# A change to a kernel

A Trainium2 kernel in raw Bass. Each change is traced through the code before it is run; then its result is given, and at the end why.

## The inputs

From the reference program:

~~~python
kernel_name = 'mk_gnn_resnorm_d2_gnn_r32_d7d7f8'
~~~

The reference program's inputs, by name, type and shape:

~~~text
x: float32 [3125, 256]
src: int32 [50000]
dst: int32 [50000]
L0_gnn_W0: float32 [256, 512]
L0_gnn_b0: float32 [256]
L0_gnn_W1: float32 [256, 512]
L0_gnn_b1: float32 [256]
L1_gnn_W_self: float32 [256, 256]
L1_gnn_W_neigh: float32 [256, 256]
~~~

## The kernel

This version passes the check below. Parts that the changes do not touch are left out, as marked.

~~~python
from contextlib import ExitStack
import concourse.bass as bass
from concourse import mybir
N, E, F = 3125, 50000, 256
P = 125
NT = N // P
CH = E // P
SLAB = N + 3
G = 4
# ... lines 10 to 17 stand in the diff
DQ = 4
DR = (NT + DQ - 1) // DQ
BT = 5
NB = NT // BT
# ... lines 22 to 25 left out
ROUND = 12582912.0
TG = [7, 6, 6, 6]
TG0 = [0, 7, 13, 19]
F32, F16, I32 = mybir.dt.float32, mybir.dt.float16, mybir.dt.int32
ALU = mybir.AluOpType
ACT = mybir.ActivationFunctionType
X = mybir.AxisListType.X
ds = bass.ds
def gnn(nc, x, src, dst, w0, b0, w1, b1, wself, wneigh, out):
    ctx = ExitStack()
    with ctx:
        sem_names = set()
        def sem(name):
            assert name not in sem_names
            sem_names.add(name)
            return ctx.enter_context(nc.semaphore(name))
# ... lines 42 to 56 left out
        identf = keep("identf", [128, 128], F32)
        ident16 = keep("ident16", [P, P], F16)
        sel8 = keep("sel8", [P, 9, 8], F16)
        scales = keep("scales", [128, 6], F32)
# ... lines 61 to 63 left out
        epsb = keep("epsb", [P, 1], F32)
        xs32 = xs[:, :, :].bitcast(F32)
        shared_at = keep.at
# ... lines 67 to 84 stand in the diff
        edges_i = pre("edges_i", [EG, 2, EQ, P], I32)
        edges_f = pre("edges_f", [EG, 2, EQ, P], F32)
# ... lines 87 to 114 stand in the diff
        bcol = pre("bcol", [128, 2], F32)
        junk = pre("junk", [128, 2 * F], F32)
        stat = pre("stat", [128, 8], F32)
        stat_r = pre("stat_r", [8, 2], F32)
        sv = pre("sv", [1, 2, 8], F32)
        sw = pre("sw", [1, 16], F32)
        svi = pre("svi", [1, 8], I32)
        sbits = pre("sbits", [1, 8], I32)
        srow = pre("srow", [1, 6], F32)
# ... lines 124 to 144 left out
        h1_dram = nc.dram_tensor("h1_dram", (NT, P, F), F32).ap()
        parts_dram = [nc.dram_tensor(f"parts_dram{i}", (NT, P, 2 * F), F16).ap() for i in range(2)]
        z_dram = nc.dram_tensor("z_dram", (NT, P, F), F32).ap()
# ... lines 148 to 154 stand in the diff
        dense = [bank[5], bank[6]]
        const_ready = sem("const_ready")
        src_loaded, dst_loaded = sem("src_loaded"), sem("dst_loaded")
        x_loaded, w_loaded, wn_loaded, b_loaded = sem("x_loaded"), sem("w_loaded"), sem("wn_loaded"), sem("b_loaded")
        edge_keys, win_lims, lims_rows = sem("edge_keys"), sem("win_lims"), sem("lims_rows")
        keys_t, lims_b, rows_t = sem("keys_t"), sem("lims_b"), sem("rows_t")
        diag_ready = sem("diag_ready")
        wt_psum, wt_copied, wt_stored = sem("wt_psum"), sem("wt_copied"), sem("wt_stored")
# ... lines 163 to 170 stand in the diff
        slab_stored = [sem("slab_stored0"), sem("slab_stored1")]
        x_split, x_parts, stats3 = sem("x_split"), sem("x_parts"), sem("stats3")
        deg_done, rdeg_ready = sem("deg_done"), sem("rdeg_ready")
        agg_done, agg_copied = sem("agg_done"), sem("agg_copied")
        tp_done, tp_copied = sem("tp_done"), sem("tp_copied")
        mm_done, bank_read, c_read = sem("mm_done"), sem("bank_read"), sem("c_read")
        eye_added, deg_read = sem("eye_added"), sem("deg_read")
# ... lines 178 to 191 left out
        dve_step, act_step, pool_step = sem("dve_step"), sem("act_step"), sem("pool_step")
# ... lines 193 to 200 left out
        def free_at(Q, i):
            return Q if i == 0 else Q - 1
# ... lines 203 to 216 stand in the diff
            def store_slab(t, par):
                sp.wait_ge(win_free, WT * t + WT + 2)
                sp.dma_start(c_dram[ds(t, 1), :, :].rearrange("o p n -> (o p) n"),
# ... lines 220 to 323 left out
            for i in range(BT):
                sp.wait_ge(o_stored[i], 16 * NB)
# ... lines 326 to 331 stand in the diff
                           allow_small_or_imprecise_dtypes=True).then_inc(const_ready, 1)
            nc.gpsimd.iota(inc_f[:, :], [[1, CH]], base=1, channel_multiplier=0,
                           allow_small_or_imprecise_dtypes=True).then_inc(const_ready, 1)
            nc.gpsimd.iota(rev_f[:, :], [[-1, CH]], base=CH, channel_multiplier=0,
                           allow_small_or_imprecise_dtypes=True).then_inc(const_ready, 1)
            nc.gpsimd.iota(wcol[:, :], [[0, 1]], base=0, channel_multiplier=1,
                           allow_small_or_imprecise_dtypes=True).then_inc(const_ready, 1)
            nc.gpsimd.memset(identf[:, :], 0.0).then_inc(pool_step, 1)
            nc.gpsimd.memset(ident16[:, :], 0.0).then_inc(pool_step, 1)
            nc.gpsimd.memset(sel8[:, :, :], 0.0).then_inc(pool_step, 1)
            for i in range(2):
# ... lines 343 to 349 stand in the diff
            nc.gpsimd.memset(epsb[:, :], EPS).then_inc(const_ready, 1)
            nc.gpsimd.memset(key_t[:, CH:CH + G], -1.0).then_inc(const_ready, 1)
            nc.gpsimd.memset(srcp_t[:, CH:CH + G], 0.0).then_inc(const_ready, 1)
            nc.gpsimd.memset(stat[:, :], 0.0).then_inc(const_ready, 1)
            pool.wait_ge(pool_step, 3)
            nc.gpsimd.affine_select(out=sel8[:, :, :], in_=sel8[:, :, :], compare_op=ALU.not_equal, fill=1.0, base=0,
                                    pattern=[[1, 9], [-1, 8]], channel_multiplier=0).then_inc(const_ready, 1)
# ... lines 357 to 360 left out
            with pool.Fori(0, NT) as t:
# ... lines 362 to 364 left out
                nc.gpsimd.tensor_tensor(xparts[:, 0:F], xs32[:, ds(t, 1), :].rearrange("p o f -> p (o f)"),
                                        scales[0:P, 0:1].broadcast_to([P, F]), ALU.mult).then_inc(pool_step, 1)
# ... lines 367 to 370 left out
                pool.sem_inc(x_parts, 1)
                nc.gpsimd.tensor_copy(xs[:, ds(t, 1), :].rearrange("p o f -> p (o f)"), xparts[:, :]
# ... lines 373 to 379 stand in the diff
            def step(ins):
                done[0] += 1
# ... lines 382 to 508 stand in the diff
                off = woff[:, ds(w, 1)]
                with dve.Fori(g0, g1) as j:
                    chunk = nc.s_assert_within((j - g0) * G + first, 0, CH,
# ... lines 512 to 521 stand in the diff
            step(v.reciprocal(rdeg_dst[:, :], rdeg_dst[:, :]))
            step(v.tensor_scalar(rdeg_dst[:, :], rdeg_dst[:, :], scales[0:P, 5:6], None, ALU.mult))
            dve.wait_ge(deg_summed, 1)
            v.tensor_copy(deg_rows[:, :], bank[7][0:8, 0:DQ * P]).then_inc(deg_copied, 1)
# ... lines 526 to 546 left out
            def block1(n, out):
                for i in range(BT):
                    T = n * BT + i
# ... lines 550 to 631 left out
            with dve.Fori(0, NB) as g:
                for i in range(BT):
                    T = g * BT + i
# ... lines 635 to 650 left out
                    dve.wait_ge(dve_step, base + 4)
                    dve.wait_ge(o_stored[i], g * 16)
                    v.tensor_scalar(xy[0][:, i, :], zt, mv[i % 2][:, 0:1], sd[i % 2][:, 1:2],
                                    ALU.subtract, ALU.mult).then_inc(o_ready, 1)
                    dve.wait_ge(o_ready, T + 1)
                    dve.sem_inc(n3_read, 1)
# ... lines 657 to 662 stand in the diff
                a.activation(junk[:, :], w_nat[:, 0, h, :], ACT.Abs, accum_out=stat[:, 1 + h:2 + h]
                             ).then_inc(act_step, 1)
                act.wait_ge(act_step, h + 1)
            act.sem_inc(act_sums, 1)
            for l in range(2):
                for h in range(2):
                    act.wait_ge(wt_psum, 2 * l + h + 1)
                    b = bank[6 + h]
                    a.activation(w_t[:, l, :, h * 128:(h + 1) * 128],
# ... lines 672 to 680 stand in the diff
                    act.wait_ge(win_done, w + 3)
                else:
                    g1 = act.value_load(table[0:1, 1, ds(w + 1, 1)], min_val=0, max_val=NW * CH)
                    act.wait_ge(jobs_done, g1 * G + G)
# ... lines 685 to 692 left out
            def tr_copy(t):
                for g in range(4):
                    act.wait_ge(tr_done, 4 * t + g + 1)
                    a.activation(ct[:, ds(t, 1), TG0[g] * P:(TG0[g] + TG[g]) * P].rearrange("p o (b s) -> p (o b) s", s=P),
                                 tr16[g % 2][0:P, 0:TG[g], 0:P], ACT.Copy,
                                 accum_out=deg_part[:, ds(t, 1), g:g + 1].rearrange("p o g -> p (o g)")
                                 ).then_inc(tr_free, 1)
# ... lines 700 to 705 stand in the diff
                        win_copy(tt, par, 0, quick)
# ... lines 707 to 716 stand in the diff
            act.wait_ge(slab_stored[0], 16 * 13)
            act.wait_ge(slab_stored[1], 16 * 12)
# ... lines 719 to 782 left out
            with act.Fori(0, NB) as g:
                for i in range(BT):
                    act.wait_ge(var3, g * BT + i + 1)
                    a.activation(sd[i % 2][:, 0:1], mv[i % 2][:, 1:2], ACT.Sqrt, bias=epsb[:, :]).then_inc(sd3, 1)
# ... lines 787 to 838 stand in the diff
                pe_kw = dict(start=start, stop=stop, skip_group_check=True)
                mm(bank[2 * q][0:P, 0:B0W * W], src_hot[k][:, 0:P], key_hot[k][:, 0:B0W * W], **pe_kw)
                mm(bank[2 * q + 1][0:P, 0:(NT - B0W) * W], src_hot[k][:, 0:P], key_hot[k][:, B0W * W:KEY], **pe_kw
                   ).then_inc(jobs_done, 1)
            def quick_window(t, par, u):
# ... lines 844 to 867 left out
            def transposes(t, par):
                pe.wait_ge(win_free, WT * t + WT + 2)
                for g in range(4):
                    pe.wait_ge(tr_free, 4 * t + g + 1)
                    for i in range(TG[g]):
                        last = nc.tensor.transpose(tr16[g % 2][:, i, 0:P],
                                                   slab[par][:, (TG0[g] + i) * P:(TG0[g] + i) * P + 128], ident16[:, :])
                    last.then_inc(tr_done, 1)
            def degree_sums(t, end=False):
                pe.wait_ge(tr_free, 4 * t + 6)
                for j in range(DR):
                    wd = min(DQ, NT - DQ * j) * P
                    rhs = ct[:, ds(t, 1), j * DQ * P:j * DQ * P + wd].rearrange("p o f -> p (o f)")
# ... lines 881 to 889 stand in the diff
                        one_window(tt, par, 0)
                        transposes(tt - 1, 1 - par)
                        for u in range(1, WT):
# ... lines 893 to 903 stand in the diff
            pe.wait_ge(deg_copied, 1)
            for g in range(DQ):
                last = nc.tensor.transpose(bank[7][0:P, g * 8:(g + 1) * 8], deg_rows[:, g * P:(g + 1) * P],
                                           identf[0:8, 0:8])
            last.then_inc(deg_done, 1)
# ... lines 909 to 1021 left out
            for g0, g1, s in ((1, 3, c_loaded[1]), (3, NB, c_loaded[2])):
                pe.wait_ge(s, 32)
                with pe.Fori(g0, g1) as g:
                    for i in range(BT):
                        T = g * BT + i
# ... lines 1027 to 1044 left out
~~~

## The check

Each version is built for the chip and then run in the instruction-level simulator with its race detector on. The run must end, and the outputs must be finite and agree with the reference within bounds. A version can fail by a data race, a semaphore race, a deadlock, NaN or inf, wrong values, a read of memory that it has not written, or a refusal by the build. The simulator fills memory that was never written with NaN and refuses most reads of bytes that still belong to an earlier tile.

## Change 1, to the kernel above

~~~diff
--- before.py
+++ after.py
@@ -10,8 +10,11 @@
 W = 25
 WT = P // W
 NW = N // W
-S = 5
-SH = 63
+S = 4
+J = S + 1
+XC = [0, 9, 17, 25]
+SHIFTS = [64, 32, 16]
+PACK = 128
 KEY = NT * W
 B0W = 13
 EQ, EG = 4, CH // 4
@@ -67,18 +70,19 @@
         bld = Arena(shared_at, nc.sbuf_usable_end)
         slab = [bld(f"slab{i}", [P, SLAB], F16) for i in range(2)]
         slab3 = [t[:, 0:N].rearrange("p (b d) -> p b d", d=P) for t in slab]
-        src_hot2 = [bld(f"src_hot{i}", [P, S, 128], F16) for i in range(2)]
-        key_hot2 = [bld(f"key_hot{i}", [P, S, KEY], F16) for i in range(2)]
-        src_hot = [src_hot2[0][:, k, :] for k in range(G)]
-        key_hot = [key_hot2[0][:, k, :] for k in range(G)]
-        job_key = bld("job_key", [P, NW, S], F32)
-        job_src = bld("job_src", [P, NW, S], F32)
-        iota16 = bld("iota16", [P, KEY], F16)
+        src_hot2 = [bld(f"src_hot{i}", [128, S, 128], F16) for i in range(2)]
+        key_hot2 = [bld(f"key_hot{i}", [128, S, KEY], F16) for i in range(2)]
+        src_hot = [src_hot2[0][0:P, k, :] for k in range(G)]
+        key_hot = [key_hot2[0][0:P, k, :] for k in range(G)]
+        job_key = bld("job_key", [128, S, NW], F32)
+        job_src = bld("job_src", [128, S, NW], F32)
+        iota16 = bld("iota16", [128, KEY], F16)
         key_t = bld("key_t", [P, CH + G], F32)
         srcp_t = bld("srcp_t", [P, CH + G], F32)
         deg_rows = bld("deg_rows", [8, DQ * P], F32)
         woff = bld("woff", [P, NW], F32)
-        table = bld("table", [1, 3, 128], I32)
+        table = bld("table", [1, 2, 128], I32)
+        matched = bld("matched", [1, 1], I32)
         xscaled = bld("xscaled", [P, F], F32)
         xparts = bld("xparts", [P, 2 * F], F16)
         pre = Arena(ct_at, ct_at + NT * N * 2)
@@ -87,28 +91,37 @@
         hi_f = pre("hi_f", [EG, 2, EQ, P], F32)
         srcp = pre("srcp", [EG, EQ, P], F32)
         key = pre("key", [EG, EQ, P], F32)
-        jcol = pre("jcol", [EG, EQ, P], F32)
         wlim = pre("wlim", [EG, 2, EQ], F32)
         onesq = pre("onesq", [P, P], F32)
-        gather_k = [pre(f"gather_k{i}", [EG, EQ, P], F16) for i in range(3)]
+        onesf = pre("onesf", [1, 128], F32)
+        ones_h = pre("ones_h", [EG, EG], F16)
+        before = pre("before", [EG, EQ, NW], F16)
+        firsts = pre("firsts", [EG, NW], F32)
+        win_row = pre("win_row", [EG, NW], F32)
+        slot_no = pre("slot_no", [EG, J, NW], F32)
         chunk_no = pre("chunk_no", [EG, EQ], F32)
-        slot_no = pre("slot_no", [EG, NW, S], F32)
-        onesf = pre("onesf", [1, 128], F32)
-        fdiag = pre("fdiag", [P, NW], F32)
-        firsts = pre("firsts", [EG, NW], F32)
-        want = pre("want", [EG, NW, S], F32)
-        pick = pre("pick", [EG, EQ, NW, S], F16)
-        jwin = pre("jwin", [P, NW, S], F32)
+        want = pre("want", [EG, J, NW], F32)
+        pick = pre("pick", [EG, EQ, J, NW], F32)
+        packed = pre("packed", [EG, EQ, P], F32)
+        row = [pre(f"row{i}", [P, J * P], F32) for i in range(2)]
+        row_a = pre("row_a", [P, J * P], F32)
+        row_key = pre("row_key", [P, S * 128], F32)
+        row_col = pre("row_col", [P, S * 128], F32)
+        row_src = pre("row_src", [P, S * 128], F32)
+        wstart = pre("wstart", [P, 1], F32)
+        wfirst = pre("wfirst", [P, 1], F32)
+        bits = pre("bits", [P, 16], F32)
         wdiag = pre("wdiag", [EG, 2, EQ, EG], F32)
         inc_f = pre("inc_f", [P, CH], F32)
         rev_f = pre("rev_f", [P, CH], F32)
         wcol = pre("wcol", [P, 1], F32)
+        xmax = pre("xmax", [P, 4], F32)
         cover = pre("cover", [P, CH], F32)
         cover2 = pre("cover2", [P, CH], F32)
         cover3 = pre("cover3", [P, CH], F32)
         cover4 = pre("cover4", [P, CH], F32)
         lim = pre("lim", [P, 8], F32)
-        rows = pre("rows", [1, 5, 128], F32)
+        rows = pre("rows", [1, 4, 128], F32)
         w_nat = pre("w_nat", [128, 2, 2, 2 * F], F32)
         w_t = pre("w_t", [128, 2, 4, F], F32)
         wn_nat = pre("wn_nat", [128, 2, F], F32)
@@ -148,7 +161,6 @@
         x_t = x.rearrange("(t p) f -> t p f", p=P)
         out_t = out.rearrange("(t p) f -> t p f", p=P)
         bank = [ctx.enter_context(nc.psum_tensor(f"bank{i}", [128, 512], F32)) for i in range(8)]
-        pick_bank = [[bank[0], bank[1]], [bank[2], bank[3]], [bank[4], bank[5]]]
         tr16 = [bank[4 + i][:, :].bitcast(F16).rearrange("p (k c) -> p k c", c=128) for i in range(2)]
         agg = [[bank[0], bank[1]], [bank[2], bank[3]]]
         tp = [bank[i][:, 0:2 * P].rearrange("p (c n) -> p c n", c=2) for i in (4, 7)]
@@ -163,8 +175,10 @@
         stat_ready, stat_psum, stat_red, stat_row = sem("stat_ready"), sem("stat_psum"), sem("stat_red"), sem("stat_row")
         scale_row, scale_psum, scale_ready = sem("scale_row"), sem("scale_psum"), sem("scale_ready")
         table_ready, act_sums = sem("table_ready"), sem("act_sums")
-        first_rows, picked, job_table = sem("first_rows"), sem("picked"), sem("job_table")
-        firsts_b, fdiag_ready = sem("firsts_b"), sem("fdiag_ready")
+        before_ready, firsts_b, pick_ready, picked = sem("before_ready"), sem("firsts_b"), sem("pick_ready"), sem("picked")
+        row_copied, cols_ready, cols_t, cols_copied = sem("row_copied"), sem("cols_ready"), sem("cols_t"), sem("cols_copied")
+        count_ready, counted, matched_ready = sem("count_ready"), sem("counted"), sem("matched_ready")
+        slow_step, win_rows, bound_step = sem("slow_step"), sem("win_rows"), sem("bound_step")
         win_hot, win_done, deg_summed, deg_copied = sem("win_hot"), sem("win_done"), sem("deg_summed"), sem("deg_copied")
         hot_ready, jobs_done = sem("hot_ready"), sem("jobs_done")
         win_free, tr_done, tr_free = sem("win_free"), sem("tr_done"), sem("tr_free")
@@ -203,14 +217,14 @@
         block = ctx.enter_context(nc.Block())
         @block.sync
         def _(sp):
+            sp.dma_start(edges_i[:, 1], dst.rearrange("(g q p) -> q g p", g=EQ, p=P)).then_inc(dst_loaded, 16)
             sp.dma_start(edges_i[:, 0], src.rearrange("(g q p) -> q g p", g=EQ, p=P)).then_inc(src_loaded, 16)
-            sp.dma_start(edges_i[:, 1], dst.rearrange("(g q p) -> q g p", g=EQ, p=P)).then_inc(dst_loaded, 16)
+            sp.dma_start(xs32[:, :, :], x.rearrange("(t p) f -> p t f", p=P)).then_inc(x_loaded, 16)
             sp.dma_start(w_nat[:, 0], w0.rearrange("(h p) k -> p h k", p=128)).then_inc(w_loaded, 16)
             sp.dma_start(w_nat[:, 1], w1.rearrange("(h p) k -> p h k", p=128)).then_inc(w_loaded, 16)
             sp.dma_start(wn_nat[:, :, :], wneigh.rearrange("(h p) k -> p h k", p=128)).then_inc(wn_loaded, 16)
             sp.dma_start(bcol[:, :], b0.rearrange("(h p) -> p h", p=128),
                          allow_slow_non_contiguous=True).then_inc(b_loaded, 16)
-            sp.dma_start(xs32[:, :, :], x.rearrange("(t p) f -> p t f", p=P)).then_inc(x_loaded, 16)
             sp.wait_ge(wt_copied, 4)
             sp.dma_start(wt_dram.rearrange("l p f -> p l f"), w_t[:, :, :, :].rearrange("p l c f -> p l (c f)")
                          ).then_inc(wt_stored, 16)
@@ -326,6 +340,9 @@
             sp.wait_ge(wt_stored, 16)
         @block.gpsimd
         def _(pool):
+            nc.gpsimd.iota(win_row[:, :], [[1, NW]], base=0, channel_multiplier=0,
+                           allow_small_or_imprecise_dtypes=True).then_inc(win_rows, 1)
+            nc.gpsimd.memset(ones_h[:, :], 1.0).then_inc(win_rows, 1)
             nc.gpsimd.iota(iota16[:, :], [[1, KEY]], base=0, channel_multiplier=0,
                            allow_small_or_imprecise_dtypes=True).then_inc(const_ready, 1)
             nc.gpsimd.iota(woff[:, :], [[KEY, NW]], base=0, channel_multiplier=0,
@@ -343,7 +360,11 @@
                 nc.gpsimd.memset(slab[i][:, N:SLAB], 0.0).then_inc(const_ready, 1)
             nc.gpsimd.iota(chunk_no[:, :], [[EG, EQ]], base=0, channel_multiplier=1,
                            allow_small_or_imprecise_dtypes=True).then_inc(const_ready, 1)
-            nc.gpsimd.iota(slot_no[:, :, :], [[0, NW], [1, S]], base=0, channel_multiplier=0,
+            nc.gpsimd.iota(slot_no[:, :, :], [[1, J], [0, NW]], base=0, channel_multiplier=0,
+                           allow_small_or_imprecise_dtypes=True).then_inc(const_ready, 1)
+            nc.gpsimd.iota(wstart[:, :], [[0, 1]], base=PACK, channel_multiplier=KEY * PACK,
+                           allow_small_or_imprecise_dtypes=True).then_inc(const_ready, 1)
+            nc.gpsimd.iota(wfirst[:, :], [[0, 1]], base=-1, channel_multiplier=-KEY,
                            allow_small_or_imprecise_dtypes=True).then_inc(const_ready, 1)
             nc.gpsimd.memset(onesf[:, :], 1.0).then_inc(const_ready, 1)
             nc.gpsimd.memset(onesq[:, :], 1.0).then_inc(const_ready, 1)
@@ -373,7 +394,7 @@
                                       ).then_inc(x_split, 1)
                 pool.wait_ge(x_split, t + 1)
                 pool.sem_inc(x_parts, 1)
-        NCONST = 18
+        NCONST = 20
         @block.vector
         def _(dve):
             done = [0]
@@ -382,127 +403,153 @@
                 ins.then_inc(dve_step, 1)
                 dve.wait_ge(dve_step, done[0])
             v = nc.vector
-            for j, (s, size) in enumerate(((src_loaded, P), (dst_loaded, W))):
-                dve.wait_ge(s, 16)
+            def whole_part(j, size):
                 step(v.tensor_copy(edges_f[:, j], edges_i[:, j]))
                 step(v.tensor_scalar(hi_f[:, j], edges_f[:, j], 1.0 / size, 0.5 / size - 0.5, ALU.mult, ALU.add))
                 step(v.tensor_scalar(hi_f[:, j], hi_f[:, j], ROUND, -ROUND, ALU.add, ALU.add))
+            dve.wait_ge(dst_loaded, 16)
+            whole_part(1, W)
+            step(v.tensor_reduce(wlim[:, 1, :], hi_f[:, 1], X, ALU.max))
+            dve.wait_ge(win_rows, 2)
+            for g in range(EQ):
+                last = v.tensor_scalar(before[:, g, :], win_row[:, :], wlim[:, 1, g:g + 1], None, ALU.is_gt)
+            last.then_inc(before_ready, 1)
+            dve.wait_ge(src_loaded, 16)
+            whole_part(0, P)
+            step(v.scalar_tensor_tensor(key[:, :, :], hi_f[:, 1], float(KEY - W), edges_f[:, 1], ALU.mult, ALU.add))
             v.scalar_tensor_tensor(srcp[:, :, :], hi_f[:, 0], -float(P), edges_f[:, 0], ALU.mult, ALU.add
                                    ).then_inc(edge_keys, 1)
-            step(v.scalar_tensor_tensor(key[:, :, :], hi_f[:, 1], float(KEY - W), edges_f[:, 1], ALU.mult, ALU.add))
             v.scalar_tensor_tensor(key[:, :, :], hi_f[:, 0], float(W), key[:, :, :], ALU.mult, ALU.add
                                    ).then_inc(edge_keys, 1)
-            v.tensor_copy(gather_k[0][:, :, :], hi_f[:, 1]).then_inc(edge_keys, 1)
-            step(v.scalar_tensor_tensor(jcol[:, :, :], hi_f[:, 1], -float(W), edges_f[:, 1], ALU.mult, ALU.add))
-            step(v.scalar_tensor_tensor(jcol[:, :, :], hi_f[:, 0], float(W), jcol[:, :, :], ALU.mult, ALU.add))
-            v.tensor_scalar(gather_k[1][:, :, :], jcol[:, :, :], 1.0, None, ALU.add).then_inc(edge_keys, 1)
-            v.tensor_copy(gather_k[2][:, :, :], srcp[:, :, :]).then_inc(edge_keys, 1)
-            step(v.tensor_reduce(wlim[:, 0, :], hi_f[:, 1], X, ALU.min))
-            step(v.tensor_reduce(wlim[:, 1, :], hi_f[:, 1], X, ALU.max))
+            dve.wait_ge(edge_keys, 2)
+            step(v.tensor_scalar(packed[:, :, :], key[:, :, :], 1.0, float(PACK), ALU.add, ALU.mult))
+            v.tensor_tensor(packed[:, :, :], packed[:, :, :], srcp[:, :, :], ALU.add).then_inc(pick_ready, 1)
             dve.wait_ge(const_ready, NCONST)
-            for j in range(2):
-                for g in range(EQ):
-                    last = v.tensor_scalar(wdiag[:, j, g, :], identf[0:EG, 0:EG], wlim[:, j, g:g + 1], None, ALU.mult)
-            last.then_inc(diag_ready, 1)
-            dve.wait_ge(keys_t, 1)
-            v.tensor_copy(srcp_t[:, 0:CH], bank[0][0:P, 0:CH]).then_inc(dve_step, 1)
-            done[0] += 1
-            step(v.tensor_copy(key_t[:, 0:CH], bank[1][0:P, 0:CH]))
-            dve.wait_ge(lims_b, 1)
-            step(v.tensor_scalar(cover[:, :], bank[2][0:P, 0:CH], wcol[:, :], None, ALU.is_le))
-            step(v.scalar_tensor_tensor(cover2[:, :], bank[3][0:P, 0:CH], wcol[:, :], cover[:, :], ALU.is_ge, ALU.mult))
-            step(v.tensor_tensor(cover3[:, :], cover2[:, :], rev_f[:, :], ALU.mult))
-            step(v.tensor_tensor(cover4[:, :], cover2[:, :], inc_f[:, :], ALU.mult))
-            step(v.tensor_reduce(lim[:, 0:1], cover3[:, :], X, ALU.max))
-            step(v.tensor_reduce(lim[:, 1:2], cover4[:, :], X, ALU.max))
-            step(v.tensor_scalar(lim[:, 2:3], lim[:, 0:1], -1.0, float(CH), ALU.mult, ALU.add))
-            v.tensor_scalar(fdiag[:, :], identf[0:P, 0:NW], lim[:, 2:3], None, ALU.mult).then_inc(fdiag_ready, 1)
-            step(v.tensor_tensor(lim[:, 3:4], lim[:, 1:2], lim[:, 2:3], ALU.subtract))
-            step(v.tensor_scalar(lim[:, 4:5], lim[:, 3:4], 1.0 / G, (G - 1.0) / G + 0.5 / G - 0.5, ALU.mult, ALU.add))
-            step(v.tensor_scalar(lim[:, 5:6], lim[:, 4:5], ROUND, -ROUND, ALU.add, ALU.add))
-            v.tensor_scalar(lim[:, 6:7], lim[:, 5:6], 1.0, None, ALU.max).then_inc(win_lims, 1)
-            dve.wait_ge(rows_t, 1)
-            step(v.memset(rows[:, :, :], 0.0))
-            step(v.memset(rows[:, 3, :], 1.0))
-            step(v.tensor_copy(rows[:, 0, 0:NW], bank[4][0:1, 0:NW]))
-            step(v.tensor_copy(rows[:, 2, 0:NW], bank[4][0:1, 128:128 + NW]))
-            step(v.tensor_reduce(rows[:, 4, 0:1], bank[4][0:1, 256:256 + NW], X, ALU.max))
-            step(v.tensor_tensor_scan(rows[:, 1, 1:NW + 1], rows[:, 3, 0:NW], rows[:, 2, 0:NW], 0.0, ALU.mult, ALU.add))
-            step(v.tensor_copy(table[:, 0:2, :], rows[:, 0:2, :]))
-            v.tensor_copy(table[:, 2, 0:1], rows[:, 4, 0:1]).then_inc(table_ready, 1)
             dve.wait_ge(firsts_b, 1)
-            step(v.tensor_copy(firsts[:, :], bank[5][0:EG, 0:NW]))
+            step(v.tensor_copy(firsts[:, :], bank[0][0:EG, 0:NW]))
             step(v.tensor_tensor(want[:, :, :], slot_no[:, :, :],
-                                 firsts[:, :].rearrange("p (w o) -> p w o", o=1).broadcast_to([EG, NW, S]), ALU.add))
+                                 firsts[:, :].rearrange("p (o w) -> p o w", o=1).broadcast_to([EG, J, NW]), ALU.add))
             for g in range(EQ):
-                last = v.tensor_scalar(pick[:, g, :, :], want[:, :, :], chunk_no[:, g:g + 1], None, ALU.is_equal)
-            last.then_inc(first_rows, 1)
-            dve.wait_ge(picked, 1)
-            for h, (w0_, w1_) in enumerate(((0, SH), (SH, NW))):
-                n = (w1_ - w0_) * S
-                v.tensor_copy(jwin[:, w0_:w1_, :].rearrange("p w s -> p (w s)"), pick_bank[0][h][0:P, 0:n]
-                              ).then_inc(dve_step, 1)
-                v.tensor_copy(job_src[:, w0_:w1_, :].rearrange("p w s -> p (w s)"), pick_bank[2][h][0:P, 0:n]
-                              ).then_inc(dve_step, 1)
+                v.tensor_scalar(pick[:, g, :, :], want[:, :, :], chunk_no[:, g:g + 1], None, ALU.is_equal
+                                ).then_inc(pick_ready, 1)
+            dve.wait_ge(x_loaded, 16)
+            for c in range(2):
+                v.tensor_reduce(xmax[:, c:c + 1], xs32[:, XC[c]:XC[c + 1], :].rearrange("p t f -> p (t f)"), X, ALU.max,
+                                apply_absolute_value=True).then_inc(stat_ready, 1)
+            dve.wait_ge(row_copied, 1)
+            step(v.tensor_scalar(row_a[:, 0:P], row[0][:, 0:P], wstart[:, :], None, ALU.is_lt))
+            step(v.tensor_reduce(bits[:, 0:1], row_a[:, 0:P], X, ALU.add))
+            dve.wait_ge(row_copied, 2)
+            for k, d in enumerate(SHIFTS):
+                c = 4 * k
+                v.tensor_scalar(bits[:, c + 1:c + 2], bits[:, c:c + 1], d - 0.5, None, ALU.is_gt).then_inc(dve_step, 1)
+                v.tensor_scalar(bits[:, c + 2:c + 3], bits[:, c:c + 1], d - 0.5, None, ALU.is_lt).then_inc(dve_step, 1)
                 done[0] += 2
-            dve.wait_ge(dve_step, done[0])
-            for h, (w0_, w1_) in enumerate(((0, SH), (SH, NW))):
-                n = (w1_ - w0_) * S
-                step(v.scalar_tensor_tensor(job_key[:, w0_:w1_, :].rearrange("p w s -> p (w s)"),
-                                            jwin[:, w0_:w1_, :].rearrange("p w s -> p (w s)"), float(KEY),
-                                            pick_bank[1][h][0:P, 0:n], ALU.mult, ALU.add))
-            v.scalar_tensor_tensor(job_key[:, :, :], job_key[:, :, :], -1.0,
-                                   woff[:, :].rearrange("p (w o) -> p w o", o=1).broadcast_to([P, NW, S]),
-                                   ALU.add, ALU.subtract).then_inc(job_table, 1)
-            dve.wait_ge(x_loaded, 16)
-            v.tensor_reduce(stat[0:P, 0:1], xs32[:, :, :].rearrange("p t f -> p (t f)"), X, ALU.max,
-                            apply_absolute_value=True).then_inc(stat_ready, 1)
-            dve.wait_ge(b_loaded, 16)
-            v.tensor_reduce(stat[:, 3:5], bcol[:, :].rearrange("p (h o) -> p h o", o=1), X, ALU.max,
-                            apply_absolute_value=True).then_inc(stat_ready, 1)
-            dve.wait_ge(wn_loaded, 16)
-            v.tensor_reduce(stat[:, 5:7], wn_nat[:, :, :], X, ALU.max, apply_absolute_value=True
-                            ).then_inc(stat_ready, 1)
-            dve.wait_ge(stat_psum, 1)
-            step(v.tensor_reduce(stat_r[:, 0:1], bank[5][0:8, 0:128], X, ALU.max))
-            v.tensor_reduce(stat_r[:, 1:2], bank[5][0:8, 0:128], X, ALU.add).then_inc(stat_red, 1)
-            dve.wait_ge(stat_row, 1)
-            step(v.tensor_copy(sv[:, :, :], bank[6][0:1, 0:16].rearrange("p (a b) -> p a b", a=2)))
-            step(v.tensor_tensor(sw[:, 0:1], sv[:, 0, 1:2], sv[:, 0, 2:3], ALU.max))
-            step(v.tensor_tensor(sw[:, 1:2], sv[:, 0, 3:4], sv[:, 0, 4:5], ALU.max))
-            step(v.tensor_copy(sw[:, 4:5], sv[:, 0, 0:1]))
-            step(v.tensor_tensor(sw[:, 2:3], sw[:, 4:5], sw[:, 0:1], ALU.mult))
-            step(v.tensor_tensor(sw[:, 5:6], sw[:, 2:3], sw[:, 1:2], ALU.add))
-            step(v.tensor_tensor(sw[:, 3:4], sv[:, 1, 5:6], sv[:, 1, 6:7], ALU.add))
-            step(v.tensor_scalar(sw[:, 6:7], sw[:, 3:4], 1.01 * F ** 0.5, None, ALU.mult))
-            step(v.tensor_scalar(sw[:, 8:11], sw[:, 4:7], 1e-20, None, ALU.max))
-            step(v.tensor_scalar(svi[:, 0:3], sw[:, 8:11].bitcast(I32), 0x7F800000, None, ALU.bitwise_and))
-            step(v.tensor_scalar(sbits[:, 0:3], svi[:, 0:3], -1.0, float(268 << 23), ALU.mult, ALU.add))
-            step(v.tensor_copy(srow[:, 0:3], sbits[:, 0:3].bitcast(F32)))
-            v.tensor_scalar(srow[:, 3:6], svi[:, 0:3].bitcast(F32), 2.0 ** -14, None, ALU.mult).then_inc(scale_row, 1)
-            dve.wait_ge(scale_psum, 1)
-            v.tensor_copy(scales[:, :], bank[6][:, 16:22]).then_inc(scale_ready, 1)
-            dve.wait_ge(table_ready, 1)
-            dve.wait_ge(job_table, 1)
+                dve.wait_ge(dve_step, done[0])
+                v.scalar_tensor_tensor(bits[:, c + 4:c + 5], bits[:, c + 1:c + 2], -float(d), bits[:, c:c + 1],
+                                       ALU.mult, ALU.add).then_inc(dve_step, 1)
+                n = S * 128 + sum(SHIFTS[k + 1:])
+                a, b = row[k % 2], row[(k + 1) % 2]
+                v.tensor_scalar(row_a[:, 0:n], a[:, 0:n], bits[:, c + 2:c + 3], None, ALU.mult).then_inc(dve_step, 1)
+                done[0] += 2
+                dve.wait_ge(dve_step, done[0])
+                step(v.scalar_tensor_tensor(b[:, 0:n], a[:, d:d + n], bits[:, c + 1:c + 2], row_a[:, 0:n],
+                                            ALU.mult, ALU.add))
+            moved = row[len(SHIFTS) % 2][:, 0:S * 128]
+            step(v.tensor_scalar(row_key[:, :], moved, 1.0 / PACK, -0.49, ALU.mult, ALU.add))
+            step(v.tensor_scalar(row_key[:, :], row_key[:, :], ROUND, -ROUND, ALU.add, ALU.add))
+            v.tensor_scalar(row_col[:, :], row_key[:, :], wfirst[:, :], None, ALU.add).then_inc(cols_ready, 1)
+            v.scalar_tensor_tensor(row_src[:, :], row_key[:, :], -float(PACK), moved, ALU.mult, ALU.add
+                                   ).then_inc(cols_ready, 1)
+            dve.wait_ge(cols_ready, 2)
+            step(v.tensor_scalar(row_a[:, 0:S * 128], row_col[:, :], KEY - 0.5, None, ALU.is_lt))
+            step(v.scalar_tensor_tensor(row_key[:, :], row_col[:, :], -0.5, row_a[:, 0:S * 128], ALU.is_gt, ALU.mult))
+            v.tensor_reduce(bits[:, 15:16], row_key[:, :], X, ALU.add).then_inc(count_ready, 1)
+            dve.wait_ge(cols_t, 1)
+            v.tensor_copy(job_key[:, :, :].rearrange("p s w -> p (s w)"), bank[3][:, 0:S * NW]).then_inc(cols_copied, 1)
+            dve.wait_ge(counted, 1)
+            v.tensor_copy(matched[:, :], bank[2][0:1, 256:257]).then_inc(matched_ready, 1)
+            def general_table():
+                count = [0]
+                def step(ins):
+                    count[0] += 1
+                    ins.then_inc(slow_step, 1)
+                    dve.wait_ge(slow_step, count[0])
+                step(v.tensor_reduce(wlim[:, 0, :], hi_f[:, 1], X, ALU.min))
+                for j in range(2):
+                    for g in range(EQ):
+                        last = v.tensor_scalar(wdiag[:, j, g, :], identf[0:EG, 0:EG], wlim[:, j, g:g + 1], None, ALU.mult)
+                last.then_inc(diag_ready, 1)
+                dve.wait_ge(keys_t, 1)
+                step(v.tensor_copy(srcp_t[:, 0:CH], bank[0][0:P, 0:CH]))
+                step(v.tensor_copy(key_t[:, 0:CH], bank[1][0:P, 0:CH]))
+                dve.wait_ge(lims_b, 1)
+                step(v.tensor_scalar(cover[:, :], bank[2][0:P, 0:CH], wcol[:, :], None, ALU.is_le))
+                step(v.scalar_tensor_tensor(cover2[:, :], bank[3][0:P, 0:CH], wcol[:, :], cover[:, :], ALU.is_ge, ALU.mult))
+                step(v.tensor_tensor(cover3[:, :], cover2[:, :], rev_f[:, :], ALU.mult))
+                step(v.tensor_tensor(cover4[:, :], cover2[:, :], inc_f[:, :], ALU.mult))
+                step(v.tensor_reduce(lim[:, 0:1], cover3[:, :], X, ALU.max))
+                step(v.tensor_reduce(lim[:, 1:2], cover4[:, :], X, ALU.max))
+                step(v.tensor_scalar(lim[:, 2:3], lim[:, 0:1], -1.0, float(CH), ALU.mult, ALU.add))
+                step(v.tensor_tensor(lim[:, 3:4], lim[:, 1:2], lim[:, 2:3], ALU.subtract))
+                step(v.tensor_scalar(lim[:, 4:5], lim[:, 3:4], 1.0 / G, (G - 1.0) / G + 0.5 / G - 0.5, ALU.mult, ALU.add))
+                step(v.tensor_scalar(lim[:, 5:6], lim[:, 4:5], ROUND, -ROUND, ALU.add, ALU.add))
+                v.tensor_scalar(lim[:, 6:7], lim[:, 5:6], 1.0, None, ALU.max).then_inc(win_lims, 1)
+                dve.wait_ge(rows_t, 1)
+                step(v.memset(rows[:, :, :], 0.0))
+                step(v.memset(rows[:, 3, :], 1.0))
+                step(v.tensor_copy(rows[:, 0, 0:NW], bank[4][0:1, 0:NW]))
+                step(v.tensor_copy(rows[:, 2, 0:NW], bank[4][0:1, 128:128 + NW]))
+                step(v.tensor_tensor_scan(rows[:, 1, 1:NW + 1], rows[:, 3, 0:NW], rows[:, 2, 0:NW], 0.0, ALU.mult, ALU.add))
+                v.tensor_copy(table[:, :, :], rows[:, 0:2, :]).then_inc(table_ready, 1)
+            def bound_parts():
+                v.tensor_reduce(xmax[:, 2:3], xs32[:, XC[2]:XC[3], :].rearrange("p t f -> p (t f)"), X, ALU.max,
+                                apply_absolute_value=True).then_inc(stat_ready, 1)
+                dve.wait_ge(stat_ready, 3)
+                v.tensor_reduce(stat[0:P, 0:1], xmax[:, 0:3], X, ALU.max).then_inc(stat_ready, 1)
+                dve.wait_ge(b_loaded, 16)
+                v.tensor_reduce(stat[:, 3:5], bcol[:, :].rearrange("p (h o) -> p h o", o=1), X, ALU.max,
+                                apply_absolute_value=True).then_inc(stat_ready, 1)
+                dve.wait_ge(wn_loaded, 16)
+                v.tensor_reduce(stat[:, 5:7], wn_nat[:, :, :], X, ALU.max, apply_absolute_value=True
+                                ).then_inc(stat_ready, 1)
+            def bound_rows():
+                dve.wait_ge(stat_psum, 1)
+                v.tensor_reduce(stat_r[:, 0:1], bank[6][0:8, 0:128], X, ALU.max).then_inc(stat_red, 1)
+                v.tensor_reduce(stat_r[:, 1:2], bank[6][0:8, 0:128], X, ALU.add).then_inc(stat_red, 1)
+            def bounds():
+                count = [0]
+                def step(ins):
+                    count[0] += 1
+                    ins.then_inc(bound_step, 1)
+                    dve.wait_ge(bound_step, count[0])
+                dve.wait_ge(stat_row, 1)
+                step(v.tensor_copy(sv[:, :, :], bank[6][0:1, 0:16].rearrange("p (a b) -> p a b", a=2)))
+                step(v.tensor_tensor(sw[:, 0:1], sv[:, 0, 1:2], sv[:, 0, 2:3], ALU.max))
+                step(v.tensor_tensor(sw[:, 1:2], sv[:, 0, 3:4], sv[:, 0, 4:5], ALU.max))
+                step(v.tensor_copy(sw[:, 4:5], sv[:, 0, 0:1]))
+                step(v.tensor_tensor(sw[:, 2:3], sw[:, 4:5], sw[:, 0:1], ALU.mult))
+                step(v.tensor_tensor(sw[:, 5:6], sw[:, 2:3], sw[:, 1:2], ALU.add))
+                step(v.tensor_tensor(sw[:, 3:4], sv[:, 1, 5:6], sv[:, 1, 6:7], ALU.add))
+                step(v.tensor_scalar(sw[:, 6:7], sw[:, 3:4], 1.01 * F ** 0.5, None, ALU.mult))
+                step(v.tensor_scalar(sw[:, 8:11], sw[:, 4:7], 1e-20, None, ALU.max))
+                step(v.tensor_scalar(svi[:, 0:3], sw[:, 8:11].bitcast(I32), 0x7F800000, None, ALU.bitwise_and))
+                step(v.tensor_scalar(sbits[:, 0:3], svi[:, 0:3], -1.0, float(268 << 23), ALU.mult, ALU.add))
+                step(v.tensor_copy(srow[:, 0:3], sbits[:, 0:3].bitcast(F32)))
+                v.tensor_scalar(srow[:, 3:6], svi[:, 0:3].bitcast(F32), 2.0 ** -14, None, ALU.mult).then_inc(scale_row, 1)
+            def scales_out():
+                dve.wait_ge(scale_psum, 1)
+                v.tensor_copy(scales[:, :], bank[6][:, 16:22]).then_inc(scale_ready, 1)
             def quick_hots(w, b):
                 dve.wait_ge(win_done, w + 1)
                 v.tensor_tensor(src_hot2[b][:, :, :],
-                                iota16[:, 0:128].rearrange("p (o a) -> p o a", o=1).broadcast_to([P, S, 128]),
-                                job_src[:, ds(w, 1), :].rearrange("p w (s o) -> p (w s) o", o=1).broadcast_to([P, S, 128]),
-                                ALU.is_equal)
+                                iota16[:, 0:128].rearrange("p (o a) -> p o a", o=1).broadcast_to([128, S, 128]),
+                                job_src[:, :, ds(w, 1)].broadcast_to([128, S, 128]), ALU.is_equal)
                 for s in range(S):
                     last = v.tensor_scalar(key_hot2[b][:, s, :], iota16[:, :],
-                                           job_key[:, ds(w, 1), s:s + 1].rearrange("p w s -> p (w s)"), None, ALU.is_equal)
+                                           job_key[:, s, ds(w, 1)], None, ALU.is_equal)
                 last.then_inc(win_hot, 1)
-            most = dve.value_load(table[0:1, 2, 0:1], min_val=0, max_val=CH)
-            quick = dve.If(most < S + 1)
-            with quick:
-                with dve.Fori(0, NW // 4) as m:
-                    for j in range(4):
-                        quick_hots(m * 4 + j, j % 2)
-                quick_hots(NW - 1, 0)
-            slow = dve.If(most > S)
-            with slow, dve.Fori(0, NW) as w:
+            def general_hots(w):
                 first = dve.value_load(table[0:1, 0, ds(w, 1)], min_val=0, max_val=CH)
                 g0 = dve.value_load(table[0:1, 1, ds(w, 1)], min_val=0, max_val=NW * CH)
                 g1 = dve.value_load(table[0:1, 1, ds(w + 1, 1)], min_val=0, max_val=NW * CH)
@@ -512,10 +559,34 @@
                                                skip_runtime_bounds_check_because="groups cover whole chunks up to the padding")
                     for k in range(G):
                         dve.wait_ge(jobs_done, j * G + k + 1)
-                        v.tensor_scalar(src_hot[k][:, 0:P], iota16[:, 0:P], srcp_t[:, ds(chunk + k, 1)], None,
+                        v.tensor_scalar(src_hot[k][:, 0:P], iota16[0:P, 0:P], srcp_t[:, ds(chunk + k, 1)], None,
                                         ALU.is_equal)
-                        v.tensor_scalar(key_hot[k][:, :], iota16[:, :], off, key_t[:, ds(chunk + k, 1)], ALU.add,
+                        v.tensor_scalar(key_hot[k][:, :], iota16[0:P, :], off, key_t[:, ds(chunk + k, 1)], ALU.add,
                                         ALU.is_equal).then_inc(hot_ready, 1)
+            dve.wait_ge(matched_ready, 1)
+            dve.wait_ge(cols_copied, 2)
+            total = dve.value_load(matched[0:1, 0:1], min_val=0, max_val=E)
+            with dve.If(total > E - 1):
+                quick_hots(0, 0)
+                bound_parts()
+                quick_hots(1, 1)
+                bound_rows()
+                quick_hots(2, 0)
+                bounds()
+                quick_hots(3, 1)
+                scales_out()
+                quick_hots(4, 0)
+                with dve.Fori(0, (NW - WT) // 4) as m:
+                    for j in range(4):
+                        quick_hots(m * 4 + (WT + j), (WT + j) % 2)
+            with dve.If(total < E):
+                general_table()
+                bound_parts()
+                bound_rows()
+                bounds()
+                scales_out()
+                with dve.Fori(0, NW) as w:
+                    general_hots(w)
             dve.wait_ge(tr_free, 4 * NT + 2)
             step(v.tensor_reduce(rdeg_dst[:, :], deg_part[:, :, :], X, ALU.add))
             step(v.tensor_scalar(rdeg_dst[:, :], rdeg_dst[:, :], 1.0, None, ALU.max))
@@ -657,6 +728,12 @@
         @block.scalar
         def _(act):
             a = nc.scalar
+            act.wait_ge(picked, 1)
+            a.activation(row[0][:, 0:S * P], bank[1][0:P, 0:S * P], ACT.Copy).then_inc(row_copied, 1)
+            a.activation(row[0][:, S * P:J * P], bank[2][0:P, 0:P], ACT.Copy).then_inc(row_copied, 1)
+            act.wait_ge(cols_t, 2)
+            a.activation(job_src[:, :, :].rearrange("p s w -> p (s w)"), bank[4][:, 0:S * NW], ACT.Copy
+                         ).then_inc(cols_copied, 1)
             act.wait_ge(w_loaded, 32)
             act.wait_ge(const_ready, NCONST)
             for h in range(2):
@@ -672,9 +749,6 @@
                                  b[:, :].rearrange("p (c o) -> p c o", c=4), ACT.Copy).then_inc(wt_copied, 1)
             act.sem_inc(win_free, 2)
             act.sem_inc(tr_free, 2)
-            act.wait_ge(table_ready, 1)
-            act.wait_ge(wt_stored, 16)
-            act.wait_ge(scale_ready, 1)
             def win_copy(t, par, u, quick):
                 w = t * WT + u
                 if quick:
@@ -700,6 +774,8 @@
             def copies(quick):
                 for u in range(WT):
                     win_copy(0, 0, u, quick)
+                act.wait_ge(wt_stored, 16)
+                act.wait_ge(scale_ready, 1)
                 with act.Fori(0, NT // 2) as m:
                     t = m * 2 + 1
                     for par, tt in ((1, t), (0, t + 1)):
@@ -707,10 +783,12 @@
                         tr_copy(tt - 1)
                         for u in range(1, WT):
                             win_copy(tt, par, u, quick)
-            most = act.value_load(table[0:1, 2, 0:1], min_val=0, max_val=CH)
-            with act.If(most < S + 1):
+            act.wait_ge(matched_ready, 1)
+            total = act.value_load(matched[0:1, 0:1], min_val=0, max_val=E)
+            with act.If(total > E - 1):
                 copies(True)
-            with act.If(most > S):
+            with act.If(total < E):
+                act.wait_ge(table_ready, 1)
                 copies(False)
             tr_copy(NT - 1)
             act.wait_ge(tr_done, 4 * NT)
@@ -787,52 +865,67 @@
         @block.tensor
         def _(pe):
             mm = nc.tensor.matmul
-            pe.wait_ge(const_ready, NCONST)
-            for j, (m, b) in enumerate(((srcp, bank[0]), (key, bank[1]))):
-                pe.wait_ge(edge_keys, j + 1)
+            pe.wait_ge(before_ready, 1)
+            for g in range(EQ):
+                last = mm(bank[0][0:EG, 0:NW], ones_h[:, :], before[:, g, :], start=g == 0, stop=g == EQ - 1)
+            last.then_inc(firsts_b, 1)
+            pe.wait_ge(pick_ready, 1 + EQ)
+            for j in range(J):
                 for g in range(EQ):
-                    last = nc.tensor.transpose(b[0:P, g * EG:(g + 1) * EG], m[:, g, :], identf[0:EG, 0:EG])
-            last.then_inc(keys_t, 1)
-            pe.wait_ge(diag_ready, 1)
-            for j in range(2):
-                for g in range(EQ):
-                    last = mm(bank[2 + j][0:P, g * EG:(g + 1) * EG], onesq[0:EG, :], wdiag[:, j, g, :],
-                              start=True, stop=True)
-            last.then_inc(lims_b, 1)
+                    out = bank[1 + j // S][0:P, (j % S) * P:(j % S + 1) * P]
+                    last = mm(out, pick[:, g, j, :], packed[:, g, :], start=g == 0, stop=g == EQ - 1)
+            last.then_inc(picked, 1)
             pe.wait_ge(w_loaded, 32)
-            for l in range(2):
+            def weights_t(l, h):
+                for c in range(4):
+                    last = nc.tensor.transpose(bank[6 + h][:, c * 128:(c + 1) * 128],
+                                               w_nat[:, l, h, c * 128:(c + 1) * 128], identf[:, :])
+                last.then_inc(wt_psum, 1)
+            weights_t(0, 0)
+            weights_t(0, 1)
+            for j, (m, b) in enumerate(((row_col, bank[3]), (row_src, bank[4]))):
+                pe.wait_ge(cols_ready, j + 1)
+                for k in range(S):
+                    last = nc.tensor.transpose(b[:, k * NW:(k + 1) * NW], m[:, k * 128:(k + 1) * 128], identf[0:P, 0:P])
+                last.then_inc(cols_t, 1)
+            pe.wait_ge(count_ready, 1)
+            mm(bank[2][0:1, 256:257], bits[:, 15:16], onesq[:, 0:1], start=True, stop=True).then_inc(counted, 1)
+            def more_weights_t():
                 for h in range(2):
-                    if l:
-                        pe.wait_ge(wt_copied, h + 1)
-                    for c in range(4):
-                        last = nc.tensor.transpose(bank[6 + h][:, c * 128:(c + 1) * 128],
-                                                   w_nat[:, l, h, c * 128:(c + 1) * 128], identf[:, :])
-                    last.then_inc(wt_psum, 1)
-            pe.wait_ge(fdiag_ready, 1)
-            mm(bank[5][0:EG, 0:NW], onesq[:, 0:EG], fdiag[:, :], start=True, stop=True).then_inc(firsts_b, 1)
-            pe.wait_ge(win_lims, 1)
-            mm(bank[4][0:1, 0:P], lim[:, 2:3], identf[0:P, 0:P], start=True, stop=True)
-            mm(bank[4][0:1, 128:128 + P], lim[:, 6:7], identf[0:P, 0:P], start=True, stop=True)
-            mm(bank[4][0:1, 256:256 + P], lim[:, 3:4], identf[0:P, 0:P], start=True, stop=True).then_inc(rows_t, 1)
-            pe.wait_ge(first_rows, 1)
-            pe.wait_ge(edge_keys, 5)
-            for i in range(3):
-                for h, (w0_, w1_) in enumerate(((0, SH), (SH, NW))):
+                    pe.wait_ge(wt_copied, h + 1)
+                    weights_t(1, h)
+            def general_table():
+                for j, (m, b) in enumerate(((srcp, bank[0]), (key, bank[1]))):
                     for g in range(EQ):
-                        last = mm(pick_bank[i][h][0:P, 0:(w1_ - w0_) * S], gather_k[i][:, g, :],
-                                  pick[:, g, w0_:w1_, :].rearrange("p w s -> p (w s)"), start=g == 0, stop=g == EQ - 1)
-            last.then_inc(picked, 1)
-            pe.wait_ge(job_table, 1)
-            pe.wait_ge(stat_ready, 3)
-            pe.wait_ge(act_sums, 1)
-            nc.tensor.transpose(bank[5][0:8, 0:128], stat[:, :], identf[:, :]).then_inc(stat_psum, 1)
-            pe.wait_ge(stat_red, 1)
-            pe.wait_ge(wt_copied, 4)
-            mm(bank[6][0:1, 0:8], stat_r[:, 0:1], identf[0:8, 0:8], start=True, stop=True)
-            mm(bank[6][0:1, 8:16], stat_r[:, 1:2], identf[0:8, 0:8], start=True, stop=True).then_inc(stat_row, 1)
-            pe.wait_ge(scale_row, 1)
-            mm(bank[6][:, 16:22], onesf[:, :], srow[:, :], start=True, stop=True).then_inc(scale_psum, 1)
-            pe.wait_ge(table_ready, 1)
+                        last = nc.tensor.transpose(b[0:P, g * EG:(g + 1) * EG], m[:, g, :], identf[0:EG, 0:EG])
+                last.then_inc(keys_t, 1)
+                pe.wait_ge(diag_ready, 1)
+                for j in range(2):
+                    for g in range(EQ):
+                        last = mm(bank[2 + j][0:P, g * EG:(g + 1) * EG], onesq[0:EG, :], wdiag[:, j, g, :],
+                                  start=True, stop=True)
+                last.then_inc(lims_b, 1)
+                pe.wait_ge(win_lims, 1)
+                mm(bank[4][0:1, 0:P], lim[:, 2:3], identf[0:P, 0:P], start=True, stop=True)
+                mm(bank[4][0:1, 128:128 + P], lim[:, 6:7], identf[0:P, 0:P], start=True, stop=True).then_inc(rows_t, 1)
+                pe.wait_ge(table_ready, 1)
+            def bounds_t():
+                pe.wait_ge(stat_ready, 6)
+                pe.wait_ge(act_sums, 1)
+                pe.wait_ge(wt_copied, 4)
+                nc.tensor.transpose(bank[6][0:8, 0:128], stat[:, :], identf[:, :]).then_inc(stat_psum, 1)
+            def bounds_row():
+                pe.wait_ge(stat_red, 2)
+                mm(bank[6][0:1, 0:8], stat_r[:, 0:1], identf[0:8, 0:8], start=True, stop=True)
+                mm(bank[6][0:1, 8:16], stat_r[:, 1:2], identf[0:8, 0:8], start=True, stop=True).then_inc(stat_row, 1)
+            def scales_b():
+                pe.wait_ge(scale_row, 1)
+                mm(bank[6][:, 16:22], onesf[:, :], srow[:, :], start=True, stop=True).then_inc(scale_psum, 1)
+            def first_degrees():
+                mm(bank[7][0:8, 0:DQ * P], sel8[:, 8, :], iota16[0:P, 0:DQ * P], start=True, stop=False,
+                   skip_group_check=True)
+            pe.wait_ge(matched_ready, 1)
+            pe.wait_ge(cols_copied, 2)
             pe.sem_inc(jobs_done, G)
             pe.sem_inc(win_done, 2)
             def job(q, k, start, stop):
@@ -881,9 +974,12 @@
                     last = mm(bank[7][0:8, 0:wd], sel8[:, j, :], rhs, start=False, stop=end and j == DR - 1,
                               skip_group_check=True)
                 return last
-            def windows(one_window):
+            def windows(one_window, between=()):
                 for u in range(WT):
                     one_window(0, 0, u)
+                    for action in between[u:u + 1]:
+                        action()
+                first_degrees()
                 with pe.Fori(0, NT // 2) as m:
                     t = m * 2 + 1
                     for par, tt in ((1, t), (0, t + 1)):
@@ -893,11 +989,18 @@
                             one_window(tt, par, u)
                             if u == 2:
                                 degree_sums(tt - 1)
-            mm(bank[7][0:8, 0:DQ * P], sel8[:, 8, :], iota16[:, 0:DQ * P], start=True, stop=False, skip_group_check=True)
-            most = pe.value_load(table[0:1, 2, 0:1], min_val=0, max_val=CH)
-            with pe.If(most < S + 1):
-                windows(quick_window)
-            with pe.If(most > S):
+            total = pe.value_load(matched[0:1, 0:1], min_val=0, max_val=E)
+            with pe.If(total > E - 1):
+                def weights_and_bounds():
+                    more_weights_t()
+                    bounds_t()
+                windows(quick_window, (weights_and_bounds, bounds_row, scales_b))
+            with pe.If(total < E):
+                general_table()
+                more_weights_t()
+                bounds_t()
+                bounds_row()
+                scales_b()
                 windows(window)
             transposes(NT - 1, 0)
             degree_sums(NT - 1, True).then_inc(deg_summed, 1)
~~~

### Trace

1. The hunks in order.
- Constants: `S` 5→4, with `J=5`, `XC`, `SHIFTS` and `PACK` added.
- Build arena: `src_hot2`, `key_hot2`, `job_key`, `job_src`, `iota16` go to 128 partitions, `table` to two rows, and `matched` is new.
- Pre arena: gather tiles go; `before`, `packed`, `row`, `row_a`, `row_key`, `row_col`, `row_src`, `wstart`, `wfirst`, `bits`, `xmax` come.
- PSUM: `pick_bank` goes. Semaphores: about fifteen new names.
- Sync: dst is loaded first and x earlier.
- Pool: `win_row`, `ones_h`, `wstart`, `wfirst` are added, and `NCONST` becomes 20.
- Vector: a new quick table, with the general table and bounds moved into functions inside the two branches.
- Scalar: `row` and `job_src` copies at the top; `wt_stored` and `scale_ready` waits move after the first five window copies.
- Tensor: new pick, column and count matmuls. The second layer's weight transposes and the bounds move after window 0; `first_degrees` moves after window 4.

2. Constants count. `slot_no` is replaced one for one; `wstart` and `wfirst` add two, so 18+2=20. `win_row` and `ones_h` use `win_rows`, waited at 2 before `before` is formed. PE reads `ones_h` after `before_ready`, which follows that wait. Every new constant has a writer ahead of its reader.

3. Firsts. Does `bank[0]` hold the first chunk of each window? `before[:, g, w]` is 1 where the chunk's largest window is below w. The four accumulating matmuls sum 400 chunks, with exact small counts, into [100,125]. Chunk number q+100g agrees with the load pattern. DVE reads after `firsts_b`. The number is right for sorted dst.

4. Pick matmuls. For j=0..3 the output is `bank[1]` columns 0..499; j=4 goes to `bank[2]` 0..124. Each output group closes before the next `start`, so clearing the bank's bits harms nothing. `packed` reaches about 78125*128+124, near 10.0 million, below 2^24, so fp32 holds it. PE waits `pick_ready` 1+4=5, matching one `packed` and four `pick` increments.

5. Shifts. k=0: n=512+48=560, reads `row[0]` 64..623 of 625. k=1: n=528, reads `row[1]` 32..559, of which 0..559 is written. k=2: n=512, reads `row[0]` 16..527, of which 0..527 is written. The result is in `row[1]`, which `row[3 % 2]` names. Each `done[0] += 2` follows two increments. `bits` is used at 0..2, 4..6, 8..10, 12 and 15, inside 16. There is no unwritten read.

6. Decode. With source 124 the value is key+1+0.969-0.49, i.e. 0.479 above an integer, and rounding gives key+1. An empty entry rounds to 0 and its column to -1-625w, which matches no iota entry. `row_key` is overwritten only after `cols_ready` 2, and PE reads `row_col` and `row_src`, not `row_key`. `row_a` was last read in a stepped instruction. Values stand.

7. Transposes. `m[:, k*128:(k+1)*128]` is [125,128], giving [128,125] at k*125, and 500 columns fit a bank. DVE copies `bank[3]` at `cols_t` 1; ACT copies `bank[4]` at 2, a different bank from any concurrent access. `cols_copied` is incremented by two engines, but its waits ask for the total 2. The count matmul writes `bank[2]` only after `count_ready`, which follows `row_copied` 2. No collision.

8. Hot tiles. `quick_hots` covers 0..4 statically with buffers 0,1,0,1,0; the loop has 120/4=30 trips, w=5..124, buffer (5+j)%2, so w=5 takes buffer 1 and w=124 takes buffer 0. Its wait `win_done >= w+1` is covered for w=0,1 by PE's `sem_inc(win_done, 2)`, issued after `matched_ready` and `cols_copied`, neither of which needs a window.

9. `stat_ready`: two increments before, then third chunk 3, combined maximum 4, biases 5, `wn` 6. PE waits 6 and `stat_red` 2. All from one engine, consistent.

10. Can PE's and ACT's new order complete? ACT's start: row copies, `cols_t` 2, job copy, Abs sums, then for l=0,1 and h=0,1 `act.wait_ge(wt_psum, 2 * l + h + 1)`: waits for 1, 2, 3, 4. Only after all four come `act.sem_inc(win_free, 2)` and `act.sem_inc(tr_free, 2)`. These lines did not move.
PE's `wt_psum` increments: `weights_t(0, 0)` and `weights_t(0, 1)` before the branch give 2. The third and fourth are in `more_weights_t`, called on the quick path as the action after `one_window(0, 0, 0)`. So ACT stands at `wt_psum >= 3` until PE is past window 0.

11. Does window 0 on PE need `win_free`? The body of `quick_window` is left out. The printed arithmetic narrows it: `transposes` and `store_slab` wait `WT * t + WT + 2`, i.e. five copies plus two initial credits for t=0. The two credits answer two bank pairs, and `win_done` is seeded the same way for a consumer that waits w+1. PE must wait for ACT's copy of window w-2 before rewriting the pair, and a uniform wait of w+1 on `win_free` fits the seed. For w=0 that is `win_free >= 1`.
In the kernel before, all four `wt_psum` increments preceded the windows, so the credits always arrived.

12. Walk the quick branch with that wait. PE: `wt_psum`=2, at window 0, waits `win_free >= 1`, value 0. ACT: has done `wt_copied` 2, waits `wt_psum >= 3`, value 2. DVE: builds hots 0, runs `bound_parts`, builds hots 1, then waits `stat_psum >= 1`, which PE gives in `bounds_t` after window 0. Sync waits `wt_copied >= 4`. No other engine increments `win_free` or `wt_psum` in the printed lines. The ring PE→ACT→PE is closed on every schedule.

13. Is this branch taken? About 400 edges fall in each window, and up to 497 fit after a remainder below 16; with such a draw the total is 50000, so `total > E - 1` holds. In the general branch `more_weights_t` runs before `windows`, so it is free of this ring.

14. Remaining places. `first_degrees` writes `bank[7]` after `wt_copied` 4. Bank 6 is written by `bounds_t` also after 4. The tiles overlaying `ct` are last read before `scale_ready` and `wt_stored`, both waited before the first `tr_copy`. New pre tiles of some tens of KiB per partition lie in a 156,250-byte region. Nothing else is found.

15. Weighing: the numerical table and its PSUM sharing hold up. The one fault is the initial `win_free` credit, standing behind weight copies that now depend on window 0. It rests on an unseen wait whose form the credits and the +2 offsets strongly suggest. A deadlock at window 0 is forecast.

Verdict before the run: it deadlocks (chance of passing: 14 in 100).

### Result

The version deadlocked.

~~~text
DeadlockException: Deadlock detected!
simulate(): machine quiescent with 51 timeline(s) still parked — deadlock:
  core 0 I-165: parked on SemWait { wait: SyncWait { sync_type: semaphore, id: 115, ant_name: Some("wt_copied"), wait_mode: sem_ge_imm, wait_value: Some(4), wait_reg: None }, receive_overhead_ns: 0 }
  core 0 I-2342: parked on SemWait { wait: SyncWait { sync_type: semaphore, id: 114, ant_name: Some("wt_psum"), wait_mode: sem_ge_imm, wait_value: Some(3), wait_reg: None }, receive_overhead_ns: 8 }
  core 0 I-3665: parked on SemWait { wait: SyncWait { sync_type: semaphore, id: 146, ant_name: Some("win_free"), wait_mode: sem_ge_imm, wait_value: Some(1), wait_reg: None }, receive_overhead_ns: 29 }
[cut]
~~~

## Trying a fix

Steps 10 to 12 found it: the tensor engine is parked on `win_free` 1 (I-3665), the scalar engine on `wt_psum` 3 (I-2342), sync on `wt_copied` 4 (I-165). The `win_free` credit must precede the weight copies; `tr_free` is first needed after window 5 and can stay.

~~~diff
--- before.py
+++ after.py
@@ -742,4 +742,5 @@
                 act.wait_ge(act_step, h + 1)
             act.sem_inc(act_sums, 1)
+            act.sem_inc(win_free, 2)
             for l in range(2):
                 for h in range(2):
@@ -748,5 +749,4 @@
                     a.activation(w_t[:, l, :, h * 128:(h + 1) * 128],
                                  b[:, :].rearrange("p (c o) -> p c o", c=4), ACT.Copy).then_inc(wt_copied, 1)
-            act.sem_inc(win_free, 2)
             act.sem_inc(tr_free, 2)
             def win_copy(t, par, u, quick):
~~~

Windows 0 and 1 get their credits without `wt_psum` 3, so `more_weights_t` is reached. The early readers of banks 0 to 3 are covered by `matched_ready` and `cols_copied` 2, and the weight copies use banks 6 and 7. The total of `win_free` stays the same. The bounds chain then seems to close in order. The risk is a race or wrong value in code that the deadlock hid, or in left-out lines. Chance of passing: 77 in 100.

The patched version passed the check.

The pass confirms the ring and its cure in the simulator; the patched version was not run on a chip. The moved credit adds no wait and gives up no overlap and no part of the change. The head of the scalar engine's program would also do for it. The check's run does not prove the general branch. There PE's wait for `win_lims` orders the general table's reads of banks 0 to 3 before the windows, and its wait for `table_ready` those of bank 4; the forecast leaves both out.

## Why change 1 failed

The rule comes from the code: a credit that frees the first window must not stand behind work that the other engine does after that window.

In the kernel before, the `sem_inc` lines stood in the same place, but PE issued all four `wt_psum` groups before any window.

A chip would hang too: each engine runs its own stream and these waits are met by nothing else. Not run.

The trace in hindsight. Steps 10 to 12 decided it, and the cause is the real one. Step 1 is false in one count: "about fifteen new names" of semaphores; the diff adds 12, since `firsts_b` and `picked` existed already.

Step 11 rested on the left-out body of `quick_window` and inferred the wait for `win_free` from the two credits. The message names no engine, but a wait for `win_free` 1 can be neither of the printed waits, which ask for 7 or more. It settles that wait, and it settles step 13's doubt about the branch: such a wait with the third `wt_psum` still missing fits only the quick path. The wait of sync in step 12 is confirmed as well. The pass of the patched version agrees with steps 2 to 9 in the simulator. It also bears out that `tr_free` could stay behind the weight copies: its first waiter, `transposes`, comes after window 5.

To carry over. When work is moved from before a loop to between its trips, list the other engine's waits on that work and check that no initial credit the loop needs before that work stands behind them in that engine's program.
